# A change to a kernel

A Trainium2 kernel in raw Bass. Each change is traced through the code before it is run; then its result is given, and at the end why.

## The inputs

From the reference program:

~~~python
kernel_name = 'mk_seq_postln_d1_jaxref_r4_c0cd9e'
~~~

The reference program's inputs, by name, type and shape:

~~~text
L0_attn_x: float32 [8, 512, 256]
L0_attn_w_qkv: float32 [768, 256]
L0_attn_w_proj: float32 [256, 256]
L0_attn_q_norm_w: float32 [16]
L0_attn_k_norm_w: float32 [16]
L0_ffn_norm_weight: float32 [256]
L0_ffn_router_w: float32 [8, 256]
L0_ffn_sw1: float32 [256, 1024]
L0_ffn_sb1: float32 [1024]
L0_ffn_sw2: float32 [1024, 256]
L0_ffn_sb2: float32 [256]
L0_ffn_ew1: float32 [8, 256, 1024]
L0_ffn_eb1: float32 [8, 1024]
L0_ffn_ew2: float32 [8, 1024, 256]
L0_ffn_eb2: float32 [8, 256]
~~~

## The kernel

This version passes the check below. Parts that the changes do not touch are left out, as marked.

~~~python
from contextlib import ExitStack
import numpy as np
import concourse.bass as bass
from concourse import mybir
ALU = mybir.AluOpType
ACT = mybir.ActivationFunctionType
AX = mybir.AxisListType
F32 = mybir.dt.float32
F16 = mybir.dt.float16
BF16 = mybir.dt.bfloat16
I32 = mybir.dt.int32
U32 = mybir.dt.uint32
P = 128
NB, T, D = 8, 512, 256
NH, HD = 16, 16
NT = T // P
DC = D // P
NTOK = NB * T
NTILE = NTOK // P
ROPE_THETA = 32.0
RMS_EPS = 1e-6
LN_EPS = 1e-5
FFN_EPS = 1e-8
ATT_SCALE = HD ** -0.5
WS = 16.0
# ... lines 26 to 28 left out
NE, H = 8, 1024
HC = H // P
SHARED = NE
TT = 256
REGION = NTOK + TT
TOPK = 2
N_SHARED = NTOK // TT
N_EARLY = 6
N_LATE = N_SHARED - N_EARLY
N_ROUTED = (TOPK * NTOK) // TT + NE - 1
N_TILES = N_ROUTED + N_LATE
# ... lines 40 to 44 left out
CH = H
# ... lines 46 to 54 left out
def pair(u):
    return slice(2 * u, 2 * u + 2)
# ... lines 57 to 59 left out
NPOS = 20
# ... lines 61 to 68 left out
AV = (6, 11, 16, 21)
# ... lines 70 to 75 left out
XN_ROWS_LAST = (37, 41)
XN = (42, 48)
LG = (52,)
WEIGH = (54,)
# ... lines 80 to 85 stand in the diff
LOAD_XIN = (20,)
LOAD_XT = (-51,)
UNITS = tuple(range(NPOS))
CHUNK_AT = 6
# ... lines 90 to 92 left out
TABLE = NPOS * (NB - 1) + 57
# ... lines 94 to 104 left out
    TR: ((-33, -28, -27, -26), (7, 10, 14, 18)),
}
def position(offsets, c, i):
    if offsets in OPENING and c < 2:
# ... lines 109 to 117 stand in the diff
    return [(c, i) for i in range(len(offsets)) for c in range(NB) if position(offsets, c, i) == g]
CHUNKS = tuple(range(4 * LATE_E)) + tuple(range(4 * NE, N_CHUNKS))
N_RAW = N_CHUNKS - len(CHUNKS)
assert CHUNK_AT + (len(CHUNKS) - 1) * CHUNK_GAP <= EARLY_IN - 7 and len(CHUNKS) % 2 == 0
def rows_due(g):
    return [(c, u) for c in range(NB) for u, off in enumerate(XN_ROWS if c < NB - 2 else XN_ROWS_LAST) if NPOS * c + off == g]
def chunk_due(g):
    return [k for k in range(len(CHUNKS)) if CHUNK_AT + k * CHUNK_GAP == g]
def early_order():
    pieces = [("H", 0, 0), ("H", 0, 1)]
    for m in range(1, N_EARLY):
        pieces += [("H", m, 0), ("H", m, 1), ("O", m - 1, 0), ("O", m - 1, 1)]
    return pieces + [("O", N_EARLY - 1, 0), ("O", N_EARLY - 1, 1)]
EARLY = tuple(zip(EARLY_AT, early_order()))
assert len(EARLY_AT) == 4 * N_EARLY and list(EARLY_AT) == sorted(EARLY_AT) and N_EARLY % 2 == 0
# ... lines 133 to 136 left out
DEEP = 6
SPREAD = ("E0", "L0 E1", "L1 E2", "L2 E3", "L3 E4", "L4 E5", "L5", "L6", "L7", "L8 L9")
assert len(SPREAD) == N_LATE
JOBS = [(int(j[1:]), None) if j[0] == "E" else (N_EARLY + int(j[1:]), N_ROUTED + int(j[1:]))
        for step in SPREAD for j in step.split()]
assert sorted(t for t, _ in JOBS) == list(range(N_SHARED)) and JOBS[-1][1] == N_TILES - 1
def jobs_of(i):
    k = i - N_ROUTED
    lo = sum(len(step.split()) for step in SPREAD[:k])
    return range(lo, lo + len(SPREAD[k].split()))
# ... lines 147 to 162 left out
def bank_order():
    nth = {}
    for bank, kinds in BANKS.items():
        jobs = sorted((position(offsets, c, i), name, c, i) for name, offsets in kinds
# ... lines 167 to 172 left out
def program(nc, a, S, keep):
    with ExitStack() as ctx:
        def sb(name, shape, dt):
            return ctx.enter_context(nc.sbuf_tensor(name, shape, dt))
        def ps(name, cols):
            return ctx.enter_context(nc.psum_tensor(name, [P, cols], F32))
# ... lines 179 to 208 left out
        y0 = sb("y0", [P, NT, D], F32)
# ... lines 210 to 218 left out
        mhalf = keep["mhalf"]
# ... lines 220 to 232 left out
        mv = sb("mv", [P, NT, 2], F32)
        vv = sb("vv", [P, NT, 7], F32)
# ... lines 235 to 241 left out
        pr = sb("pr", [P, NT, 2], F32)
# ... lines 243 to 247 left out
        slots = (ps("slot0", 1024), ps("slot1", 1024))
# ... lines 249 to 252 left out
    with ExitStack() as ctx:
        def sb(name, shape, dt):
            return ctx.enter_context(nc.sbuf_tensor(name, shape, dt))
        def ps(name, cols):
            return ctx.enter_context(nc.psum_tensor(name, [P, cols], F32))
        hf = sb("hf", [P, HC, TT], F32)
        hh = sb("hh", [P, 2, 2, HC, TT], F16)
# ... lines 260 to 267 left out
        with ExitStack() as once:
            def scratch(name, shape, dt):
                return once.enter_context(nc.sbuf_tensor(name, shape, dt))
# ... lines 271 to 298 left out
        acc = [final(1).rearrange("p (j d) -> p j d", j=2) for _ in range(DEEP)]
        res = [final(1).rearrange("p (j d) -> p j d", j=2) for _ in range(DEEP)]
        ob = [final(1).rearrange("p (j d) -> p j d", j=2) for _ in range(DEEP)]
        st = sb("st", [P, DEEP, 2, 6], F32)
        mean_var = sb("mean_var", [P, DEEP, 2, 2], F32)
        var_eps = sb("var_eps", [P, DEEP, 2], F32)
# ... lines 305 to 310 stand in the diff
        ybank = [ps(f"yb{i}", 512) for i in range(2)]
        tr = [ps(f"tr{i}", 512) for i in range(2)]
        def qk_bank(c, t):
            if c == 0:
                return slots[t // 2][:, (t % 2) * 2 * D:(t % 2 + 1) * 2 * D]
# ... lines 316 to 358 left out
        with nc.Block() as block:
# ... lines 360 to 511 left out
            def _(pool):
# ... lines 513 to 540 left out
                pool.tensor_copy(xnh[:, :, :, 2 * D + 1:2 * D + 2].rearrange("p b t o -> p (b t) o"),
                                 line_i[:].unsqueeze(1).broadcast_to([P, 2 * NT, 1])).then_inc(S("tagged"), 1)
                hd2 = HD // 2
                def swap(n):
# ... lines 545 to 552 left out
                    pool.tensor_tensor(r1[:, :, :, 0:hd2], q4[:, :, :, hd2:HD],
                                       stab[:, t, :, 0:hd2].unsqueeze(2).broadcast_to([P, 2, NH, hd2]),
                                       ALU.mult).then_inc(S("swap_done"), 1)
                    pool.tensor_tensor(r1[:, :, :, hd2:HD], q4[:, :, :, 0:hd2],
                                       stab[:, t, :, hd2:HD].unsqueeze(2).broadcast_to([P, 2, NH, hd2]),
                                       ALU.mult).then_inc(S("swap_done"), 1)
# ... lines 559 to 563 left out
                def nat_twice(n):
                    pool.wait_ge(S("nat_lo"), n + 1)
                    q, k = halves_words(n)[:, 0], halves_words(n)[:, 1]
                    pool.tensor_copy(q[:, :, HD:2 * HD], q[:, :, 0:HD]).then_inc(S("nat_ready"), 1)
                    pool.tensor_copy(k[:, :, HD:2 * HD].rearrange("p h (s d) -> p h s d", s=2),
                                     k[:, :, 0:HD].rearrange("p h (s d) -> p h s d", s=2)[:, :, ::-1, :]
# ... lines 570 to 588 stand in the diff
                        if c >= 2:
                            pool.wait_ge(S(f"scattered{c % 2}"), 16 * TOPK * NT * (c // 2))
                        pool.tensor_scalar(xnh[:, c % 2, :, 2 * D], tile_f[:], float(T * c), None, ALU.add
                                           ).then_inc(S("tagged"), 1)
# ... lines 593 to 597 left out
                def known(i):
                    h, par, slot = i // 2, i % 2, i % 4
# ... lines 600 to 607 left out
                    pool.tensor_scalar(moved, second, e_all[:, i:i + 1], float(NTOK), ALU.is_equal, ALU.mult
                                       ).then_inc(S("dest_known"), 1)
                    pool.tensor_tensor(found, number, line, ALU.add).then_inc(S("dest_known"), 1)
                    pool.wait_ge(S("dest_known"), 4 * i + 2)
                    pool.tensor_tensor(found, found, moved, ALU.add).then_inc(S("dest_known"), 1)
                    pool.wait_ge(S("dest_known"), 4 * i + 3)
                    pool.tensor_copy(dest[:, slot, 0:nj], found).then_inc(S("dest_known"), 1)
                def shifted(c, u):
# ... lines 616 to 622 stand in the diff
                        nat_twice(4 * c + t)
                    for c, t in due(QN, g - 1):
                        if c >= 1:
                            nat_high(4 * c + t)
# ... lines 627 to 634 left out
                    for kind, m, q in early_due(g - 1):
                        if kind == "H" and q == 1:
                            if m == 0:
                                pool.wait_ge(S("b2s_in"), 16)
                            if m == N_EARLY - 1:
# ... lines 640 to 642 left out
                            pool.tensor_tensor(rs[:, m % 2], rs[:, m % 2], b2s[:].unsqueeze(1).broadcast_to([P, 2, D]),
                                               ALU.add).then_inc(S("e_biased"), 1)
                steps(step)
                def scatter_output(i):
                    h, par, slot = i // 2, i % 2, i % 4
# ... lines 648 to 650 left out
                    pool.wait_ge(S("y_ready"), N_EARLY + i + 1)
                    for j in range(rows_of(h, par) // P):
                        pool.indirect_dma_start(a["y_tok"], bass.IndirectOffsetOnAxis(ap=dest[:, slot, j:j + 1], axis=0),
                                                yb[:, par, j, :], None).then_inc(S(f"y_scattered{par}"), 16)
                def pre_add(k):
                    pool.wait_ge(S(f"pre_in{k % 2}"), 16 * (k // 2 + 1))
                    pool.tensor_tensor(rs[:, k % 2], rs[:, k % 2], b2s[:].unsqueeze(1).broadcast_to([P, 2, D]),
                                       ALU.add).then_inc(S("pre_added"), 1)
                def root(n):
                    slot = n % DEEP
                    pool.wait_ge(S("f_var"), 2 * n + 2)
                    pool.tensor_tensor(rstd[:, slot, :], var_eps[:, slot, :], mhalf[:], ALU.pow).then_inc(S("f_rstd"), 1)
                    pool.wait_ge(S("f_rstd"), n + 1)
                    pool.tensor_tensor(shift[:, slot, :], rstd[:, slot, :], mean_neg[:, slot, :], ALU.mult
                                       ).then_inc(S("f_shift"), 1)
                for i in range(N_ROUTED):
                    if i + 2 <= R_LAST:
                        known(i + 2)
                    scatter_output(i)
# ... lines 670 to 676 stand in the diff
                nc.scalar.preload_act_table_set("natural_log_exp_and_others")
                w = 3 * D
                act.wait_ge(S("wqkv_in"), 16)
                act.activation(wqkv[:, 0, :, 0:2 * D], stage[:, :, 0:2 * D], ACT.Copy, scale=WS).then_inc(S("w_hi"), 1)
# ... lines 681 to 683 left out
                act.activation(wqkv[:, 0, :, 2 * D:w], stage[:, :, 2 * D:w], ACT.Copy, scale=WS).then_inc(S("w_hi"), 1)
                def split_more():
                    act.activation(wproj[:, 0, :, :], stage[:, :, w:w + D], ACT.Copy, scale=WS).then_inc(S("w_hi"), 1)
                    act.activation(wrout[:, 0, :, :], stage[:, :, w + D:], ACT.Copy, scale=RS).then_inc(S("w_hi"), 1)
                act.wait_ge(S("vst_one"), 1)
                act.wait_ge(S("eps_made"), 1)
                def exps(b, p):
                    g, u = p // 5, p % 5
                    s = 4 * b + g
                    act.wait_ge(S("unit_ready"), 20 * b + p + 1)
                    if u == 0 and s >= 2:
                        act.wait_ge(S("pv_done"), s - 1)
                    pp = prob[:, g % 2]
                    slot = slots[p % 2]
                    r = slice(2 * (u // 2), 2 * (u // 2) + 2)
                    if u in (0, 2):
                        dst, src = pp[:, r, 0:512], slot[:, :].rearrange("p (x q) -> p x q", x=2)
                    elif u in (1, 3):
                        dst, src = pp[:, r, 512:1024], slot[:, :].rearrange("p (x q) -> p x q", x=2)
                    else:
                        dst = pp[:, :, 1024:PW].rearrange("p (i x) q -> p i x q", x=2)
                        src = slot[:, :].rearrange("p (x i q) -> p i x q", x=2, i=2)
                    act.activation(dst, src, ACT.Exp, scale=ATT_SCALE).then_inc(S("exp_done"), 1)
                def attended(c, g):
                    act.wait_ge(S("pv_done"), 4 * c + g + 1)
                    act.activation(raw[:, c % 2, g, :], pv_bank[:, :], ACT.Copy).then_inc(S("pv_free"), 1)
# ... lines 710 to 765 left out
                def early_step(g):
                    if g == EARLY_IN:
                        act.wait_ge(S("tk_done"), NT * NB)
                        act.wait_ge(S("v_done"), 2 * NB)
# ... lines 770 to 772 left out
                    for kind, m, q in early_relu_due(g):
                        if kind == "H":
                            early_hidden(m, q)
                            if q == 1 and m + 2 < N_EARLY:
                                early_x(m + 2)
                    for kind, m, q in early_due(g - 3):
                        if kind == "O" and q == 1:
                            if m == N_EARLY - 1:
                                act.wait_ge(S("tb"), TB_OPS)
                                load_rows(1, 0)
                            act.wait_ge(S("y_ready"), m + 1)
                            act.dma_start(a["resid"][m * TT:(m + 1) * TT, :].rearrange("(j p) d -> p j d", p=P), yb[:, m % 2]
                                          ).then_inc(S(f"y_stored{m % 2}"), 16)
                            if m + 2 < N_EARLY:
# ... lines 787 to 793 stand in the diff
                        copied(c, t)
                    for c, t in due(TR, g):
                        act.wait_ge(S("tq_done"), 4 * c + t + 1)
# ... lines 797 to 808 left out
                    for c, u in due(V, g):
# ... lines 810 to 812 left out
                        act.activation(vst[:, c % 2, pair(u), :, 0:HD],
                                       ma[:, :].rearrange("p (t h d) -> p t h d", t=2, d=HD), ACT.Copy,
                                       scale=1.0 / WS).then_inc(S("ma_free"), 1)
# ... lines 816 to 843 left out
                def hidden(h, par, late=False):
# ... lines 845 to 849 left out
                    act.wait_ge(S("y_done"), m - 1)
                    for c in range(HC):
                        if c % 2 == 0:
                            act.wait_ge(S("h_done"), m * (HC // 2) + c // 2 + 1)
                        bias = b1[:, e * HC + c:e * HC + c + 1] if late else b1[:, bass.ds(e * HC + c, 1)]
                        act.activation(hf[:, c, 0:size], hb[c // 2][:, (c % 2) * TT:(c % 2) * TT + size], ACT.Relu,
                                       bias=bias, scale=1.0 / WS).then_inc(S("relu_done"), 1)
                        if c % (HC // 2) == HC // 2 - 1:
                            cs = slice(c + 1 - HC // 2, c + 1)
                            act.wait_ge(S("relu_done"), m * HC + c + 1)
                            act.activation(hh[:, par, 0, cs, 0:size], hf[:, cs, 0:size], ACT.Copy).then_inc(S("h_hi"), 1)
                    if not isinstance(h, int) and late or isinstance(h, int) and N_ROUTED <= i + 2 < N_TILES:
                        row = (i + 2 + N_EARLY - N_ROUTED) * P
# ... lines 863 to 865 left out
                def step(h, par, i):
                    if i is None or i + 3 <= R_LAST:
                        load_rows(h + 1 + par, 1 - par)
                    hidden(h + par, 1 - par, i == R_LAST)
                def split(h, par):
                    k = h * 2 + (par + 4 * LATE_E - 2)
                    wait_apart(act, S, f"chunk_in{par}", h * 16 + 16 * (len(CHUNKS) // 2))
# ... lines 873 to 884 stand in the diff
                    if i + 1 < N_TILES:
                        hidden((i + 1) // 2, (i + 1) % 2, True)
                    if i > N_ROUTED:
                        for n in jobs_of(i - 1):
                            finish(n)
                for n in jobs_of(N_TILES - 1):
                    finish(n)
            @block.vector
            def _(dve):
                def then(ins, name, count):
                    ins.then_inc(S(name), 1)
                    dve.wait_ge(S(name), count)
# ... lines 897 to 903 left out
                def low(k, dst, lo, hi, scale):
                    dve.wait_ge(S("w_hi"), k + 1)
                    dve.scalar_tensor_tensor(dst[:, 1, :, :], stage[:, :, lo:hi], scale, dst[:, 0, :, :],
                                             ALU.mult, ALU.subtract).then_inc(S("w_lo"), 1)
# ... lines 908 to 955 left out
                    then(dve.tensor_tensor(t0, flat[1], flat[1], ALU.mult), "ry_sq", k)
                    then(dve.scalar_tensor_tensor(t1, flat[0], -0.5, t0, ALU.mult, ALU.mult), "ry_err", k)
                    then(dve.scalar_tensor_tensor(flat[2], t1, 1.5, flat[1], ALU.add, ALU.mult), "rn_done", k)
# ... lines 959 to 970 left out
                def averaged(c, t):
                    bank, free = mb, "mb_free"
# ... lines 973 to 975 left out
                    dve.tensor_tensor(an[:, t % 2, :].rearrange("p (h d) -> p h d", d=HD), o3[:, :, 0:HD],
                                      rcp[:, t, :].unsqueeze(2).broadcast_to([P, NH, HD]),
                                      ALU.mult).then_inc(S(free), 1)
                def split_attended(c, u):
                    for t in (2 * u, 2 * u + 1):
                        dve.wait_ge(S("mb_free"), NTH["nat", c, t] + 1)
                    then(dve.tensor_copy(anh[:, pair(u), 0, :], an[:]), "an_hi", 2 * c + u + 1)
                    then(dve.tensor_tensor(anh[:, pair(u), 1, :], an[:], anh[:, pair(u), 0, :], ALU.subtract),
                         "an_ready", 2 * c + u + 1)
                def added(c, u):
# ... lines 986 to 989 left out
                    dve.scalar_tensor_tensor(y0[:, pair(u), :].rearrange("p t d -> p (t d)"), mb[:, :], 1.0 / WS,
                                             xin[:, pair(u), :].rearrange("p t d -> p (t d)"),
                                             ALU.mult, ALU.add).then_inc(S("mb_free"), 1)
                    dve.wait_ge(S("mb_free"), NTH["proj", c, u] + 1)
                    for t in (2 * u, 2 * u + 1):
                        dve.bn_stats(st6[:, t, :], y0[:, t, :]).then_inc(S("y0_done"), 1)
                    for t in (2 * u, 2 * u + 1):
# ... lines 997 to 1006 stand in the diff
                        dve.wait_ge(S(f"scattered{c % 2}"), 16 * TOPK * NT * (c // 2))
                    for t in (2 * u, 2 * u + 1):
                        dve.wait_ge(S("x1_done"), 4 * c + t + 1)
                        dve.scalar_tensor_tensor(xnf[:, t % 2, :], y0[:, t, :], vv[:, t, 5:6], ffn_nw[:],
                                                 ALU.mult, ALU.mult).then_inc(S("xnf_done"), 1)
                    dve.wait_ge(S("xnf_done"), 4 * c + 2 * u + 2)
                    then(dve.tensor_copy(xnh[:, c % 2, pair(u), 0:D], xnf[:]), "xn_hi", k)
                    then(dve.tensor_tensor(xnh[:, c % 2, pair(u), D:2 * D], xnf[:], xnh[:, c % 2, pair(u), 0:D],
                                           ALU.subtract), "xn_lo", k)
                def chosen(c):
                    dve.wait_ge(S("lg_done"), c + 1)
                    then(dve.tensor_scalar(lg[:].rearrange("p t e -> p (t e)"), mc[:, 0:NT * NE], 1.0 / RS, None, ALU.mult),
# ... lines 1019 to 1030 left out
                    dve.tensor_tensor(mh[:], oh[:, :, 0, :], oh[:, :, 1, :], ALU.add).then_inc(S("mh_ready"), 1)
# ... lines 1032 to 1202 left out
                def then_apart(ins, name, count):
                    ins.then_inc(S(name), 1)
                    wait_apart(dve, S, name, count)
# ... lines 1206 to 1225 left out
                def started(n):
                    i, slot = JOBS[n][1], n % DEEP
                    dve.wait_ge(S(f"res_in{slot}"), 16 * (n // DEEP + 1))
                    if n >= DEEP:
                        dve.wait_ge(S("out_ready"), 2 * (n - DEEP + 1))
                    dve.wait_ge(S("y_done"), N_EARLY + i + 1)
                    dve.scalar_tensor_tensor(acc[slot], ybank[i % 2][:, :].rearrange("p (j d) -> p j d", j=2), 1.0 / WS,
                                             res[slot], ALU.mult, ALU.add).then_inc(S("y_ready"), 1)
                def add_routed(n, nth, base):
                    s, slot = JOBS[n][0], n % DEEP
                    dve.wait_ge(S(f"y_in{slot}"), (n // DEEP + 1) * (TOPK * 16))
                    dve.wait_ge(S(f"res_in{slot}"), 16 * (n // DEEP + 1))
                    if base is acc:
                        dve.wait_ge(S("y_ready"), N_EARLY + JOBS[n][1] + 1)
                    elif n >= DEEP:
                        dve.wait_ge(S("out_ready"), 2 * (n - DEEP + 1))
                    for k in range(TOPK):
                        for j in range(2):
                            col = s * 2 * TOPK + j * TOPK + k
                            dve.scalar_tensor_tensor(acc[slot][:, j, :], yk[slot][:, k, j, :], keep["weights"][:, col:col + 1],
                                                     (base if k == 0 else acc)[slot][:, j, :],
                                                     ALU.mult, ALU.add).then_inc(S("weighted"), 1)
                        dve.wait_ge(S("weighted"), nth * 4 + 2 + 2 * k)
                    dve.sem_inc(S("routed_added"), 1)
                def finish_add(n):
                    i, slot = JOBS[n][1], n % DEEP
                    dve.wait_ge(S("y_done"), N_EARLY + i + 1)
# ... lines 1253 to 1258 stand in the diff
                        dve.bn_stats(st[:, slot, j, :], acc[slot][:, j, :]).then_inc(S("f_st"), 1)
                    for j in range(2):
                        wait_apart(dve, S, "f_st", n * 2 + 1 + j)
                        dve.bn_aggr(mean_var[:, slot, j, :], st[:, slot, j, :]).then_inc(S("f_mv"), 1)
                    dve.wait_ge(S("f_mv"), n * 2 + 2)
                    dve.tensor_scalar(mean_neg[:, slot, :], mean_var[:, slot, :, 0], -1.0, None, ALU.mult
                                      ).then_inc(S("f_var"), 1)
                    dve.tensor_scalar(var_eps[:, slot, :], mean_var[:, slot, :, 1], LN_EPS, None, ALU.add).then_inc(S("f_var"), 1)
                def step(h, par, i):
                    if i is None or i + 2 <= R_LAST:
# ... lines 1269 to 1273 left out
                def split(h, par):
                    k = h * 2 + (par + 4 * LATE_E - 2)
                    wait_apart(dve, S, "chunk_hi", h * 2 + (par + len(CHUNKS) - 1))
                    dve.scalar_tensor_tensor(split_w(k, 1), raw_w(k), WS, split_w(k, 0), ALU.mult, ALU.subtract
# ... lines 1278 to 1326 stand in the diff
                        last = pe.matmul(out, ident_b[:], mask_b[:, 0:diag[0], :], start=False, stop=True, skip_group_check=True)
                    last.then_inc(S("unit_ready"), 1)
                def attended(c, g):
                    s = 4 * c + g
                    pe.wait_ge(S("exp_done"), 5 * (s + 1))
                    if g == 0:
                        pe.wait_ge(S("ma_free"), NTH["v", c, 1] + 1)
                    if s >= 1:
                        pe.wait_ge(S("pv_free"), NTH["av", c, g])
                    for j in range(NT):
                        for r in range(4):
                            last = pe.matmul(pv_bank[32 * r:32 * r + 32, P * j:T],
                                             vst[:, c % 2, j, 4 * g + r, :],
                                             prob[:, g % 2, r, SEG[j]:SEG[j] + T - P * j],
                                             start=(j == 0), stop=(j == NT - 1), skip_group_check=True)
                    last.then_inc(S("pv_done"), 1)
                def product(out, c, t, cols):
                    for n, (x, y, k) in enumerate(sorted(pieces) if c == 0 else pieces):
# ... lines 1345 to 1348 left out
                        last = pe.matmul(out, xTh[:, c % 2, x, k, P * t:P * t + P], wqkv[:, y, k, cols],
                                         start=(n == 0), stop=(n == len(pieces) - 1))
                    return last
                def stacked(c, t):
# ... lines 1353 to 1355 left out
                    for i in range(8):
                        last = pe.transpose(ma[:, 64 * i:64 * i + 64].bitcast(F16),
# ... lines 1358 to 1361 left out
                    for i in range(8):
                        last = pe.transpose(mc[:, 64 * i:64 * i + 64].bitcast(F16),
                                            halves(n)[:, 1, 2 * i:2 * i + 2, :].rearrange("p h d -> p (h d)"), ident_h[:])
                    last.then_inc(S("tk_done"), 1)
                def rows_turned(bank, rows, u):
                    for j in range(2):
                        for k in range(4):
                            i = 64 * (4 * j + k)
                            last = pe.transpose(bank[:, i:i + 64].bitcast(F16),
                                                rows[:, 2 * u + j, P * k:P * k + P], ident_h[:])
                    return last
                def counted():
                    pe.wait_ge(S("msum_done"), NB + 1)
                    pe.wait_ge(S("mc_free"), NTH["rank", NB - 1, 0] + 1)
                    for s in range(NT):
                        last = pe.matmul(mc[:, 64:64 + NE], ones_h[:], msum[:, s, :], start=(s == 0), stop=(s == NT - 1))
                    last.then_inc(S("counted"), 1)
                PIECES = ((0, 0), (0, 1), (1, 0))
                def early_hidden(m, q):
# ... lines 1381 to 1385 left out
                    for hc in range(q * HC // 2, (q + 1) * HC // 2):
# ... lines 1387 to 1389 left out
                        for c in range(DC):
                            for x, w in PIECES:
                                col = c * 2 * CH + w * CH + hc * P
                                last = pe.matmul(hb[hc // 2][:, (hc % 2) * TT:(hc % 2) * TT + TT],
# ... lines 1394 to 1398 left out
                def turn_rows(h, par):
# ... lines 1400 to 1407 left out
                    for k in range(4):
                        for j in range(rows_of(h, par) // P):
                            c = (2 * k + j) * 64
                            last = pe.transpose(tr[par][:, c:c + 64].bitcast(F16), xg[:, par, j, P * k:P * k + P], ident[:])
                    last.then_inc(S("tr_done"), 1)
                def early_output(m, j):
                    if j == 0:
                        pe.wait_ge(S("h_lo"), 2 * (m + 1))
                        if m >= 2:
                            pe.wait_ge(S("y_ready"), m - 1)
                        elif m == 0:
                            pe.wait_ge(S("pv_free"), NTH["av", NB - 1, 3] + 1)
                        else:
                            pe.wait_ge(S("ma_free"), NTH["v", NB - 1, 1] + 1)
                    n = 0
                    for hc in range(HC):
                        for x, w in PIECES:
                            col = (DC + hc * D // CH) * 2 * CH + w * CH + hc * D % CH
                            last = pe.matmul(ybank[m % 2][:, j * D:(j + 1) * D], hh[:, m % 2, x, hc, P * j:P * j + P],
                                             wts_s[:, col:col + D], start=(n == 0), stop=(n == 3 * HC - 1))
                            n += 1
                    if j == 1:
                        last.then_inc(S("y_done"), 1)
                def step(g):
                    for c, p in due(UNITS, g):
# ... lines 1433 to 1441 stand in the diff
                        if c >= 1:
                            pe.wait_ge(S("xT_lo"), c + NT)
                            if c >= 2 or t >= 2:
                                pe.wait_ge(S("ma_free"), NTH["qk", c, t])
                        product(qk_bank(c, t), c, t, slice(0, 2 * D)).then_inc(S("qk_done"), 1)
                    for c, u in due(V, g):
                        pe.wait_ge(S("ma_free"), NTH["v", c, u])
                        pe.wait_ge(S("w_hi"), 2)
                        for j in range(2):
                            last = product(ma[:, j * D:(j + 1) * D], c, 2 * u + j, slice(2 * D, 3 * D))
                        last.then_inc(S("v_done"), 1)
                    for c, t in due(NAT, g):
# ... lines 1454 to 1456 left out
                        for q in range(4):
                            last = pe.transpose(mb[:, P * q:P * q + P], raw[:, c % 2, q, P * t:P * t + P], ident_f[:])
                        last.then_inc(S("nat_done"), 1)
# ... lines 1460 to 1463 left out
                    for c, u in due(PROJ, g):
# ... lines 1465 to 1467 left out
                        for j in range(2):
                            for n, (x, y, k) in enumerate(pieces):
                                last = pe.matmul(mb[:, j * D:(j + 1) * D], aT[:, u, j, x * DC + k, :], wproj[:, y, k, :],
                                                 start=(n == 0), stop=(n == len(pieces) - 1))
                        last.then_inc(S("proj_done"), 1)
# ... lines 1473 to 1476 left out
                    for c, _ in due(LG, g):
                        pe.wait_ge(S("mc_free"), max(NTH["lg", c, 0], NTH["xn", c, 1] + 1))
                        four = [(x, y, k) for k in range(DC) for x in range(2) for y in range(2)]
                        for t in range(NT):
                            for n, (x, y, k) in enumerate(four):
                                last = pe.matmul(mc[:, t * NE:(t + 1) * NE], xnT[:, t // 2, x * DC + k, t % 2, :], wrout[:, y, k, :],
                                                 start=(n == 0), stop=(n == len(four) - 1))
                        last.then_inc(S("lg_done"), 1)
                    for c, _ in due(RANK, g):
# ... lines 1486 to 1492 left out
                                      start=False, stop=False, skip_group_check=True)
                        for i in range(NT):
                            last = pe.matmul(mc[:, 0:NT * NE].rearrange("p (t e) -> p t e", e=NE), ones_h[:],
# ... lines 1496 to 1501 stand in the diff
                        else:
                            if m == N_EARLY - 1 and q == 1:
                                turn_rows(0, 0)
# ... lines 1505 to 1507 left out
                            if m == N_EARLY - 1 and q == 1:
# ... lines 1509 to 1512 left out
                def weights(e, chunk, w, col, n):
                    if e is None:
                        return wts_s[:, chunk * 2 * CH + w * CH + col:chunk * 2 * CH + w * CH + col + n]
                    return wts[:, bass.ds(e * EW + (chunk * 2 * CH + w * CH + col), n)]
# ... lines 1517 to 1519 left out
                def hidden_product(h, par, e, k):
                    hc, n = divmod(k, DC * len(PIECES))
                    c, (x, w) = n // len(PIECES), PIECES[n % len(PIECES)]
                    size = rows_of(h, par)
                    if hc % 2 == 0 and n == 0:
                        pe.wait_ge(S("relu_done"), (N_EARLY + h * 2 + par - 1) * HC + hc + 2)
                    ins = pe.matmul(hb[hc // 2][:, (hc % 2) * TT:(hc % 2) * TT + size],
                                    weights(e, c, w, hc * P, P), xgT[:, par, x * DC + c, 0:size],
                                    start=(n == 0), stop=(n == DC * len(PIECES) - 1))
                    if hc % 2 and n == DC * len(PIECES) - 1:
                        ins.then_inc(S("h_done"), 1)
                def output_product(h, par, e, k):
                    i = h * 2 + par
                    j, n = divmod(k, HC * len(PIECES))
                    hc, (x, w) = n // len(PIECES), PIECES[n % len(PIECES)]
                    if k == 0:
                        pe.wait_ge(S("h_lo"), (N_EARLY + i) * 2 + 1)
# ... lines 1537 to 1547 stand in the diff
                        e = None
                        pe.wait_ge(S(f"x_in{par}"), (h - first(par) + N_EARLY // 2 + 1) * 16)
                    else:
                        e = expert_of(i)
# ... lines 1552 to 1555 left out
                def output(h, par, e):
                    for k in range(rows_of(h, par) // P * HC * len(PIECES)):
                        output_product(h, par, e, k)
                def addresses(e_in, e_out, hc, n_out):
                    for c in range(DC):
                        for w in range(2):
                            pe.lower_ap(weights(e_in, c, w, hc * P, P), for_matmul_weights=True)
# ... lines 1563 to 1600 left out
def layer(nc, a):
    with ExitStack() as ctx:
        named = {}
        def S(name):
            if name not in named:
                named[name] = ctx.enter_context(nc.semaphore(name))
            return named[name]
        keep = {
            "slots": ctx.enter_context(nc.sbuf_tensor("keep_slots", [P, 2 * NTILE], F32)),
            "weights": ctx.enter_context(nc.sbuf_tensor("keep_weights", [P, 2 * NTILE], F32)),
            "msum": ctx.enter_context(nc.sbuf_tensor("keep_msum", [P, NT, NE], F16)),
            "tab": ctx.enter_context(nc.sbuf_tensor("keep_tab", [1, 2, N_ROUTED], I32)),
            "ends": ctx.enter_context(nc.sbuf_tensor("keep_ends", [1, NE], I32)),
            "mhalf": ctx.enter_context(nc.sbuf_tensor("keep_mhalf", [P, 2], F32)),
            "ident": ctx.enter_context(nc.sbuf_tensor("keep_ident", [P, P], F16)),
# ... lines 1616 to 1651 left out
~~~

## The check

Each version is built for the chip and then run in the instruction-level simulator with its race detector on. The run must end, and the outputs must be finite and agree with the reference within bounds. A version can fail by a data race, a semaphore race, a deadlock, NaN or inf, wrong values, a read of memory that it has not written, or a refusal by the build. The simulator fills memory that was never written with NaN and refuses most reads of bytes that still belong to an earlier tile. The race detector takes semaphore waits and drains, with what follows from them, as order. Queue order serves between TensorE's matmuls and transposes, except in the row-tile case below; on another engine it does not order a compute instruction's write after an earlier compute instruction's read, whatever the distance. It also counts as data races, when nothing orders them, two engines on one PSUM bank and 32-partition quadrant, reads included; two matmuls from different row tiles of one tiling mode into one bank and quadrant; and two Pool instructions in which different Q7 cores both read or both write the same 16 partitions, the cores being counted from each operand's start partition. A wait on an engine's compute instruction covers its earlier compute instructions. Most reads of SBUF or PSUM bytes last written under another tensor's name are refused, padding included.

## Change 1, to the kernel above

~~~diff
--- before.py
+++ after.py
@@ -80,6 +80,8 @@
 RANK = (56,)
 SCATTER = (58, 59, 61, 63)
 SCATTER_2 = (64, 66, 67, 68)
+SPACED = (58, 60, 62, 66)
+SPACED_2 = (67, 68, 70, 72)
 STORE = (39, 43)
 STORE_XT = (43, 49)
 SPLIT_X = (-33,)
@@ -109,9 +111,9 @@
         return OPENING[offsets][c][i]
     return NPOS * c + offsets[i]
 def dispatch_position(c, t, k):
-    if k == 0:
-        return NPOS * c + SCATTER[t]
-    return NPOS * c + (SCATTER_2[t] if c < NB - 1 else SCATTER[-1])
+    if c >= NB - 2:
+        return NPOS * c + (SCATTER[t] if k == 0 else SCATTER_2[t] if c < NB - 1 else SCATTER[-1])
+    return NPOS * c + (SPACED if k == 0 else SPACED_2)[t]
 DISPATCHED = sorted(((c, t, k) for c in range(NB) for t in range(len(SCATTER)) for k in range(TOPK)),
                     key=lambda job: (dispatch_position(*job), job[0], job[2], job[1]))
 def due(offsets, g):
@@ -305,6 +307,9 @@
         rstd = sb("rstd_f", [P, DEEP, 2], F32)
         shift = sb("shift_f", [P, DEEP, 2], F32)
         mean_neg = sb("mean_neg_f", [P, DEEP, 2], F32)
+        root_ln = sb("root_ln", [P, 2], F32)
+        root_0 = sb("root_0", [P, 2], F32)
+        root_nt = sb("root_nt", [P, 2, 2], F32)
         tab = keep["tab"]
         ident = keep["ident"]
         hb = [ps(f"hb{i}", 512) for i in range(4)]
@@ -570,19 +575,13 @@
                                      ).then_inc(S("nat_ready"), 1)
                 def norms(c, u):
                     k = 2 * c + u + 1
-                    v = [vv[:, pair(u), i] for i in range(6)]
                     pool.wait_ge(S("var_ready"), k)
-                    pool.tensor_tensor(v[1], v[0], mhalf[:], ALU.pow).then_inc(S("norm_steps"), 1)
-                    pool.wait_ge(S("norm_steps"), 4 * k - 3)
+                    pool.tensor_tensor(vv[:, pair(u), 4:6], vv[:, pair(u), 0:2],
+                                       mhalf[:].unsqueeze(1).broadcast_to([P, 2, 2]), ALU.pow).then_inc(S("norms_ready"), 1)
+                    pool.wait_ge(S("norms_ready"), k)
                     pool.wait_ge(S("mean_neg"), k)
-                    pool.tensor_tensor(vv[:, pair(u), 6], v[1], mv[:, pair(u), 0], ALU.mult).then_inc(S("shift_made"), 1)
-                    pool.tensor_tensor(v[2], v[1], v[1], ALU.mult).then_inc(S("norm_steps"), 1)
-                    pool.wait_ge(S("norm_steps"), 4 * k - 2)
-                    pool.tensor_tensor(v[3], v[2], mv[:, pair(u), 1], ALU.mult).then_inc(S("norm_steps"), 1)
-                    pool.wait_ge(S("norm_steps"), 4 * k - 1)
-                    pool.tensor_scalar(v[4], v[3], FFN_EPS, None, ALU.add).then_inc(S("norm_steps"), 1)
-                    pool.wait_ge(S("norm_steps"), 4 * k)
-                    pool.tensor_tensor(v[5], v[4], mhalf[:], ALU.pow).then_inc(S("norms_ready"), 1)
+                    pool.tensor_tensor(vv[:, pair(u), 6], vv[:, pair(u), 4], mv[:, pair(u), 0], ALU.mult
+                                       ).then_inc(S("shift_made"), 1)
                 def scatter(c, t, k):
                     if k == 0 and t == 0:
                         pool.wait_ge(S("slots_ready"), c + 1)
@@ -616,7 +615,7 @@
                     for t in (2 * u, 2 * u + 1):
                         pool.wait_ge(S("norms_ready"), 2 * c + u + 1)
                         pool.wait_ge(S("shift_made"), 2 * c + u + 1)
-                        pool.tensor_scalar(y0[:, t, :], y0[:, t, :], vv[:, t, 1:2], vv[:, t, 6:7], ALU.mult, ALU.add
+                        pool.tensor_scalar(y0[:, t, :], y0[:, t, :], vv[:, t, 4:5], vv[:, t, 6:7], ALU.mult, ALU.add
                                            ).then_inc(S("x1_done"), 1)
                 def step(g):
                     for c, t in due(QN, g - 3):
@@ -670,7 +669,7 @@
                     if i % 4 == 3:
                         pre_add(i // 4)
                 pre_add(N_LATE - 1)
-                for n in range(N_SHARED):
+                for n in range(N_SHARED - 1):
                     root(n)
             @block.scalar
             def _(act):
@@ -787,7 +786,9 @@
                                 early_rest(m + 2)
                 def step(g):
                     for c, p in due(UNITS, g):
-                        exps(c, p)
+                        if p % 2 == 0:
+                            exps(c, p)
+                            exps(c, p + 1)
                     for c, i in due(AV, g - 1):
                         attended(c, i)
                     for c, t in due(QK, g):
@@ -873,12 +874,20 @@
                     wait_apart(act, S, "chunk_lo", h * 2 + (par + len(CHUNKS) - 2))
                     act.activation(split_w(k, 0), raw_w(k), ACT.Copy, scale=WS).then_inc(S("chunk_hi"), 1)
                 routed_split(act, step, split)
+                def last_root():
+                    slot = (N_SHARED - 1) % DEEP
+                    act.wait_ge(S("f_var"), 2 * N_SHARED - 1)
+                    act.activation(root_ln[:], var_eps[:, slot, :], ACT.Ln).then_inc(S("ln_done"), 1)
+                    act.wait_ge(S("ln_done"), 2 * NB + 1)
+                    act.activation(root_0[:], root_ln[:], ACT.Exp, scale=-0.5).then_inc(S("ry_ready"), 1)
                 def finish(n):
                     slot = n % DEEP
+                    if n == N_SHARED - 1:
+                        last_root()
                     act.wait_ge(S("f_shift"), n + 1)
                     if n >= DEEP:
                         act.wait_ge(S(f"out_stored{slot}"), 16 * (n // DEEP))
-                    for j in range(2):
+                    for j in range(2 if n < N_SHARED - 1 else 1):
                         act.activation(ob[slot][:, j, :], acc[slot][:, j, :], ACT.Identity, bias=shift[:, slot, j:j + 1],
                                        scale=rstd[:, slot, j:j + 1]).then_inc(S("out_ready"), 1)
                 for i in range(N_ROUTED, N_TILES):
@@ -997,10 +1006,17 @@
                         dve.wait_ge(S("y0_done"), 4 * c + t + 1)
                         dve.bn_aggr(mv[:, t, :], st6[:, t, :]).then_inc(S("mv_done"), 1)
                     dve.wait_ge(S("mv_done"), 4 * c + 2 * u + 2)
+                    k = 2 * c + u + 1
                     dve.tensor_scalar(vv[:, pair(u), 0], mv[:, pair(u), 1], LN_EPS, None, ALU.add
-                                      ).then_inc(S("var_ready"), 1)
+                                      ).then_inc(S("var_steps"), 1)
                     dve.tensor_scalar(mv[:, pair(u), 0], mv[:, pair(u), 0], -1.0, None, ALU.mult
                                       ).then_inc(S("mean_neg"), 1)
+                    dve.wait_ge(S("var_steps"), 3 * k - 2)
+                    then(dve.reciprocal(vv[:, pair(u), 2], vv[:, pair(u), 0]), "var_steps", 3 * k - 1)
+                    then(dve.tensor_tensor(vv[:, pair(u), 3], vv[:, pair(u), 2], mv[:, pair(u), 1], ALU.mult),
+                         "var_steps", 3 * k)
+                    dve.tensor_scalar(vv[:, pair(u), 1], vv[:, pair(u), 3], FFN_EPS, None, ALU.add
+                                      ).then_inc(S("var_ready"), 1)
                 def normalised(c, u):
                     k = 2 * c + u + 1
                     if c >= 2:
@@ -1253,6 +1269,24 @@
                     flat = acc[slot].rearrange("p j d -> p (j d)")
                     then_apart(dve.scalar_tensor_tensor(flat, ybank[i % 2][:, :], 1.0 / WS, flat, ALU.mult, ALU.add),
                                "y_ready", N_EARLY + i + 1)
+                def last_half(j):
+                    n = N_SHARED - 1
+                    i, slot = JOBS[n][1], n % DEEP
+                    if j == 0:
+                        dve.wait_ge(S("y_half"), 1)
+                    else:
+                        dve.wait_ge(S("y_done"), N_EARLY + i + 1)
+                    then_apart(dve.scalar_tensor_tensor(acc[slot][:, j, :], (ybank[i % 2], tr[1])[j][:, 0:D], 1.0 / WS,
+                                                        acc[slot][:, j, :], ALU.mult, ALU.add), "y_ready", N_EARLY + i + 1 + j)
+                    then_apart(dve.bn_stats(st[:, slot, j, :], acc[slot][:, j, :]), "f_st", n * 2 + 1 + j)
+                    dve.bn_aggr(mean_var[:, slot, j, :], st[:, slot, j, :]).then_inc(S("f_mv"), 1)
+                def last_moments():
+                    n = N_SHARED - 1
+                    slot = n % DEEP
+                    dve.wait_ge(S("f_mv"), n * 2 + 2)
+                    dve.tensor_scalar(var_eps[:, slot, :], mean_var[:, slot, :, 1], LN_EPS, None, ALU.add).then_inc(S("f_var"), 1)
+                    dve.tensor_scalar(mean_neg[:, slot, :], mean_var[:, slot, :, 0], -1.0, None, ALU.mult
+                                      ).then_inc(S("f_var"), 1)
                 def measured(n):
                     slot = n % DEEP
                     for j in range(2):
@@ -1278,49 +1312,73 @@
                                              ).then_inc(S("experts_in"), 4)
                     wait_apart(dve, S, "experts_in", h * 8 + (4 * par + 16 * LATE_E - 4))
                     dve.sem_inc(S("chunk_lo"), 1)
+                def last_refined():
+                    slot = (N_SHARED - 1) % DEEP
+                    dve.wait_ge(S("ry_ready"), 2 * NB + 1)
+                    then(dve.tensor_tensor(root_nt[:, 0], root_0[:], root_0[:], ALU.mult), "ry_sq", 2 * NB + 1)
+                    then(dve.scalar_tensor_tensor(root_nt[:, 1], var_eps[:, slot, :], -0.5, root_nt[:, 0],
+                                                  ALU.mult, ALU.mult), "ry_err", 2 * NB + 1)
+                    then(dve.scalar_tensor_tensor(rstd[:, slot, :], root_nt[:, 1], 1.5, root_0[:], ALU.add, ALU.mult),
+                         "rn_done", 2 * NB + 1)
+                    dve.wait_ge(S("f_shift"), N_SHARED - 1)
+                    then(dve.tensor_tensor(shift[:, slot, :], rstd[:, slot, :], mean_neg[:, slot, :], ALU.mult),
+                         "f_shift", N_SHARED)
+                    dve.wait_ge(S(f"out_stored{slot}"), 16 * ((N_SHARED - 1) // DEEP))
+                    dve.tensor_scalar(ob[slot][:, 1, :], acc[slot][:, 1, :], rstd[:, slot, 1:2], shift[:, slot, 1:2],
+                                      ALU.mult, ALU.add).then_inc(S("out_ready"), 1)
                 routed_split(dve, step, split)
+                last = N_SHARED - 1
                 for i in range(N_ROUTED, N_TILES):
-                    last = N_SHARED - 1
-                    if i + 1 == N_TILES - 1:
-                        add_routed(last, last - len(jobs_of(i)) - len(jobs_of(i + 1)) + 1, res)
+                    if i + 3 == N_TILES:
+                        add_routed(last - 1, last - 3, res)
+                    if i + 2 == N_TILES:
+                        add_routed(last, last - 1, res)
                     if i + 1 < N_TILES:
                         split_hidden((i + 1) // 2, (i + 1) % 2)
                     for n in jobs_of(i):
-                        if n != last:
-                            add_routed(n, n + (i + 1 >= N_TILES - 1), acc if JOBS[n][1] is not None else res)
-                        else:
-                            finish_add(n)
+                        if n == last:
+                            last_half(0)
+                            last_half(1)
+                            last_moments()
+                            continue
+                        if n < last - 1:
+                            add_routed(n, n + (i + 3 >= N_TILES) + (i + 2 >= N_TILES), acc if JOBS[n][1] is not None else res)
                         measured(n)
-                    if i < N_TILES - 1:
+                    if i + 2 == N_TILES:
+                        finish_add(last - 1)
+                    elif i + 1 < N_TILES:
                         started(job_of(i))
+                last_refined()
             @block.tensor
             def _(pe):
                 pe.wait_ge(S("w_hi"), 1)
                 pe.wait_ge(S("xT_hi"), 1)
                 pe.wait_ge(S("const_ready"), 2)
                 pieces = [(x, y, c) for c in range(DC) for x, y in ((0, 0), (0, 1), (1, 0))]
+                def blocks(p):
+                    g, u = p // 5, p % 5
+                    if u in (0, 2):
+                        return [(2 * g + u // 2, 0, 0)], (1, slice(0, P))
+                    if u in (1, 3):
+                        return [(2 * g + u // 2, 3, 0), (2 * g + u // 2, 1, P)], (2, slice(0, 2 * P))
+                    return [(2 * g, 2, 0), (2 * g + 1, 2, 256)], (2, slice(0, 512))
                 def scores(b, p):
-                    g, u = p // 5, p % 5
                     par = b % 2
                     i = 20 * b + p
                     if i >= 2:
                         pe.wait_ge(S("exp_done"), i - 1)
                     slot = slots[p % 2]
-                    if u in (0, 2):
-                        jobs, diag = [(2 * g + u // 2, 0, 0)], (1, slice(0, P))
-                    elif u in (1, 3):
-                        jobs, diag = [(2 * g + u // 2, 3, 0), (2 * g + u // 2, 1, P)], (2, slice(0, 2 * P))
-                    else:
-                        jobs, diag = [(2 * g, 2, 0), (2 * g + 1, 2, 256)], (2, slice(0, 512))
-                    for n, (pr, j, col) in enumerate(jobs):
+                    for n, (pr, j, col) in enumerate(blocks(p)[0]):
                         for x in range(2):
                             rows = slice(64 * x, 64 * x + 64)
                             pe.matmul(slot[:, 512 * x + col:512 * x + col + T - P * j],
                                       stk[rows, par, 1, pr, P * j:P * j + P],
                                       stk[rows, par, 0, pr, P * j:T], start=(n == 0), stop=False, skip_group_check=True)
+                def masked(p):
+                    slot, diag = slots[p % 2], blocks(p)[1]
                     for x in range(2):
                         out = slot[:, 512 * x:512 * x + 512][:, diag[1]]
-                        if u == 4:
+                        if p % 5 == 4:
                             out = out.rearrange("p (i q) -> p i q", i=2)[:, :, 0:P]
                         else:
                             out = out.rearrange("p (i q) -> p i q", q=P)
@@ -1433,9 +1491,11 @@
                         if p == 0:
                             pe.wait_ge(S("ma_free"), NTH["tq", c, NT - 1] + 1)
                             pe.wait_ge(S("mc_free"), NTH["tk", c, NT - 1] + 1)
-                        scores(c, p)
-                    for c, i in due(AV, g):
-                        attended(c, i)
+                        if p % 2 == 0:
+                            for k in (p, p + 1):
+                                scores(c, k)
+                            for k in (p, p + 1):
+                                masked(k)
                     for c, t in due(TR, g):
                         stacked(c, t)
                     for c, t in due(QK, g):
@@ -1496,6 +1556,8 @@
                                              msum[:, i, :].unsqueeze(1).broadcast_to([P, NT, NE]),
                                              start=False, stop=(i == NT - 1), skip_group_check=True)
                         last.then_inc(S("rank_done"), 1)
+                    for c, i in due(AV, g):
+                        attended(c, i)
                     for kind, m, q in early_due(g):
                         if kind == "H":
                             early_hidden(m, q)
@@ -1537,11 +1599,16 @@
                         pe.wait_ge(S("y_ready"), N_EARLY + i - 1)
                     if j == 0 and n == HC // 2 * len(PIECES):
                         pe.wait_ge(S("h_lo"), (N_EARLY + i + 1) * 2)
-                    ins = pe.matmul(ybank[par][:, j * D:(j + 1) * D], hh[:, par, x, hc, P * j:P * j + P],
+                    bank = ybank[par][:, j * D:(j + 1) * D]
+                    if isinstance(h, int) and i == N_TILES - 1 and j == 1:
+                        bank = tr[1][:, 0:D]
+                    ins = pe.matmul(bank, hh[:, par, x, hc, P * j:P * j + P],
                                     weights(e, DC + hc * D // CH, w, hc * D % CH, D),
                                     start=(n == 0), stop=(n == HC * len(PIECES) - 1))
                     if (j + 1) * P == rows_of(h, par) and n == HC * len(PIECES) - 1:
                         ins.then_inc(S("y_done"), 1)
+                    elif isinstance(h, int) and i == N_TILES - 1 and n == HC * len(PIECES) - 1:
+                        ins.then_inc(S("y_half"), 1)
                 def hidden(h, par, late=False):
                     i = h * 2 + par
                     if late:
~~~

### Trace

**Step 1, the hunks in order.**
- `SPACED`, `SPACED_2`, `dispatch_position`: new Pool scatter positions for chunks 0 to 5.
- `root_ln`, `root_0`, `root_nt`: 8 + 8 + 16 bytes per partition.
- `norms`, `shifted`, `added`: part of the variance chain moves to DVE. `vv` columns 1 and 4 change roles, `norm_steps` goes and `var_steps` comes.
- Pool `root`: stops at job 14.
- ACT `exps` and PE `scores`/`masked`: units run in pairs. `attended` moves later in the PE step.
- `last_root`, `last_refined`, `finish`: the root of job 15 uses ACT and DVE, and half 1 of its output is written by DVE.
- `last_half`, `last_moments`, the DVE tail loop: job 14 is routed early, and job 15 is read in halves from `ybank[0]` and `tr[1]`, with a new semaphore `y_half`.
- `output_product`: the last tile's second half goes to `tr[1]`.

**Step 2, dispatch.** For c=0, k=0 sits at 58, 60, 62, 66 and k=1 at 67, 68, 70, 72. Chunk 1 starts at 78. Does the wait `scattered{c%2} >= 16*TOPK*NT*(c//2)` ever stand ahead of its own scatters on Pool? For c=2 it stands at position 98, needing the eight scatters of c=0, issued by 72. For c=5 the last is 172, and c=6 starts at 178. DVE's `normalised` for c=7 comes no earlier than 140+37=177, after 172. `XN_ROWS` for smaller c is left out. The index preparation inside the scatter is also left out. The next RANK is at 20c+76, after 72.

**Step 3, variance chain.** DVE writes column 0 = var+eps, column 2 = 1/column 0, column 3 = column 2 × var, column 1 = column 3 + FFN_EPS. Pool raises columns 0:2 to -0.5 into 4:6. Formerly column 1 squared was 1/(var+eps), so the math agrees. `shifted` reads 4:5, `normalised` reads 5:6. Shapes: `vv[:, pair(u), 4:6]` is [P,2,2], and `mhalf` is broadcast to [P,2,2].

**Step 4, its counts.** For k=1 `var_steps` reaches 1, 2, 3, with waits at 3k-2=1, 3k-1=2 and 3k=3. For k=2 they are 4, 5, 6, and for k=16 they are 46, 47, 48. `var_ready` rises once per k, after column 1, and covers the earlier column 0. `mean_neg` is still waited for. Could DVE overwrite columns 0 to 3 while Pool still reads them for the previous chunk? `normalised(c,u)` waits `x1_done`, which follows Pool's `norms`, and precedes the next chunk's `added` as far as positions show. Waits on `norm_steps` in unprinted lines cannot be checked.

**Step 5, unit pairs.** At p=0 PE runs `scores` 0 and 1, then `masked` 0 and 1. `scores(p+1)` waits `exp_done >= 20b+p`, that is, exps through p-1, done in ACT's step p-2. So no cycle. At p=18 the wait for 19 needs exps through 17, ACT step 16. Each slot has two banks, and each starts with `start=(n == 0)`. The masks come afterwards with `start=False`, and the other slot's starts clear other banks only. The two row tiles x=0 and x=1 write different banks, as `512 * x` shows. `unit_ready` is still raised once per unit in order.

Slot 1 is now written at step 0 for c=0, where `qk_bank` had used it for t=2,3. The p==0 waits on `tq` and `tk` for t=3 follow the reading of all those products.

**Step 6, prob buffers.** `exps` of p=15 moves to step 14 and waits `pv_done >= 4c+2`, produced by AV offset 11. p=5 moves to step 4 and needs group 3 of chunk c-1, at offset 1. Both are earlier on PE. `attended(c,0)` at 6 needs five exps, issued by ACT step 4. ACT's `attended` uses `g - 1`, so AV at the end of PE step g-1 still precedes it. AV remains ahead of `early_due`, where `early_output(0)` takes its bank.

**Step 7, job numbering.** N_ROUTED=39, N_TILES=49. `jobs_of`: 39→0, 40→1,2, ... 44→9,10, 45→11, 46→12, 47→13, 48→14,15. At i=46, `add_routed(14, 12)`: jobs 0 to 11 are twelve earlier ones, correct. Job 12 gets 13. At i=47, job 15 gets 14 and job 13 gets 13+2=15. All `weighted` waits match. Job 14 waits `out_ready >= 18`: jobs 0 to 8, finished by ACT at i=44. Job 15 waits 20, through job 9, at ACT i=45. Their roots need `f_var` 18 and 20, from DVE steps 43 and 44. The gathers for `y_in` are not printed; needing slots of jobs 8 and 9, nothing visible makes them late.

**Step 8, y_ready and banks.** `started(13)` brings 53, `finish_add(14)` 54, `last_half` 55 and 56, as N_EARLY+i+1+j says. `finish_add(14)` waits for tile 47's `y_done`, as the removed `started(14)` did. Its addend in `acc[2]` was settled by the last `weighted` wait. Does DVE read a bank PE is writing? `y_half` rises at the last j=0 matmul. PE then writes `tr[1]` while DVE reads `ybank[0]`, separate banks. Half 1 waits `y_done`. PE entered `ybank[0]` after `y_ready >= 53`, tile 46 read. `tr[1]` was last turned for routed tile 37, since late tiles wait `x_in`, and its readers preceded tile 37's hidden products. `isinstance(h, int)` keeps the loop tiles out.

**Step 9, moments.** `measured(14)` leaves `f_st` 30, then 31 and 32. `f_mv` ends at 32. `f_var` is 30 before `last_moments`; 31 is `var_eps`, exactly what `last_root` awaits. Is `mean_neg` (32) ordered before DVE reads it for `shift`? The wait after `ry_sq` covers the earlier DVE instruction, so yes. Ln lies in the preloaded natural-log-exp set; the Trainium skill names that set as holding both. Newton: `(−0.5·v·y²+1.5)·y`, correct. The counts 2*NB+1 for `ln_done`, `ry_ready`, `ry_sq` rest on 2*NB earlier increments, only partly printed.

**Step 10, shared semaphores.** `f_shift`: DVE waits 15 before making 16, so `finish(14)` cannot be met by DVE's increment. `out_ready`: DVE's increment needs `ry_ready`, made after ACT's `ln_done` wait, which covers `finish(14)`. So 30 is complete first. The two increments to 31 and 32 are unordered, harmless to a wait for 32. A store waiting for 31 alone would break, but the store lines are left out. `rstd` and `shift` slot 3 were last read by `finish(9)`, covered by `out_ready >= 20`. `ob[3]` is covered by `out_stored3 >= 32`, jobs 3 and 9.

**Step 11, weighing.** No printed line gives a fault. The riskiest new access is DVE's read of `ybank[0]` during PE's second half, closed by `bank = tr[1][:, 0:D]` and `y_half`. What remains open includes the unseen store wait on `out_ready` and the unseen counts behind 2*NB+1. The forecast is that this version should pass.

Verdict before the run: it passes the check (chance of passing: 77 in 100).

### Result

The version passed the check. It also gave the right result on a Trainium2 chip.

## Why change 1 passed

A near version failed with a data race:

~~~text
PsumBankConflict: PSUM bank conflict (core 0): DVE READ(yb0) and the earlier PE WRITE(yb0) both use PSUM bank 4, partitions 0-31, and nothing orders them: the earlier instruction is PE instruction #8536 and engine DVE is only synchronized with PE instructions through #8513.
Prior Instruction I-19170 :  PE Matmult out=[dt.float32@yb0_set+256:[[512, 128], [1, 256]]] in=[dt.float16@wts_s_set+7936:[[8192, 128], [1, 256]], dt.float16@hh_set+1920:[[8192, 128], [1, 128]]] start_tensor_calc=False stop_tensor_calc=False tile_size=(128, 128) tile_position=(0, 0) 
[cut]
~~~

From that version to this one:

~~~diff
--- before.py
+++ after.py
@@ -1277,5 +1277,5 @@
                     else:
                         dve.wait_ge(S("y_done"), N_EARLY + i + 1)
-                    then_apart(dve.scalar_tensor_tensor(acc[slot][:, j, :], ybank[i % 2][:, j * D:(j + 1) * D], 1.0 / WS,
+                    then_apart(dve.scalar_tensor_tensor(acc[slot][:, j, :], (ybank[i % 2], tr[1])[j][:, 0:D], 1.0 / WS,
                                                         acc[slot][:, j, :], ALU.mult, ALU.add), "y_ready", N_EARLY + i + 1 + j)
                     then_apart(dve.bn_stats(st[:, slot, j, :], acc[slot][:, j, :]), "f_st", n * 2 + 1 + j)
@@ -1600,5 +1600,8 @@
                     if j == 0 and n == HC // 2 * len(PIECES):
                         pe.wait_ge(S("h_lo"), (N_EARLY + i + 1) * 2)
-                    ins = pe.matmul(ybank[par][:, j * D:(j + 1) * D], hh[:, par, x, hc, P * j:P * j + P],
+                    bank = ybank[par][:, j * D:(j + 1) * D]
+                    if isinstance(h, int) and i == N_TILES - 1 and j == 1:
+                        bank = tr[1][:, 0:D]
+                    ins = pe.matmul(bank, hh[:, par, x, hc, P * j:P * j + P],
                                     weights(e, DC + hc * D // CH, w, hc * D % CH, D),
                                     start=(n == 0), stop=(n == HC * len(PIECES) - 1))
~~~

The easiest break is the last tile, whose output is now consumed in halves. For `i = 48`, `par = 0`, PE raises `y_half` after the last j=0 matmul and goes straight on to the j=1 matmuls. DVE, released by `y_half`, reads half 0 in `ybank[0]` at that time. The line that keeps this legal is `bank = tr[1][:, 0:D]`. DVE matches it with `(ybank[i % 2], tr[1])[j][:, 0:D]` and waits for `y_done` before half 1.

The near version kept both halves in `ybank[0]`. Its message shows a DVE read of `yb0` against PE #8536, which writes `yb0_set+256`, the second half's columns. DVE is synchronized only through #8513, 23 instructions earlier; likely that is the `y_half` matmul, and the read is `last_half(0)`. The columns are disjoint, yet the bank and partitions 0-31 are shared.

The rule comes from the check's statement, the message and the Trainium skill's PSUM page: two engines may not use one bank and quadrant unordered, whatever the columns, and on trn2 this raises `PSUM_COLLISION`. The near version on a chip was not run. `tr[1]` is free, since late tiles take their rows through `x_in` and the last turn into it was for routed tile 37.

The trace in hindsight. The forecast was right. Step 8 decided it: it asked whether DVE reads a bank that PE is writing, and closed that with the separate banks and `y_ready >= 53`. Recounted: 39 routed tiles of 49; `weighted` bases 12, 13, 14, 15 for jobs 14, 12, 15, 13; `y_ready` 53 to 56; `f_var` 31 for `last_root`. Step 2 left the scatter's index preparation open, step 4 unprinted `norm_steps` waits, step 7 the gathers, step 9 the earlier increments behind `2*NB+1`, and step 10 the store's wait on `out_ready`. The pass shows that none of these fails under the check; the separate chip run gave the right result, which does not prove every order there.

To carry over. When a change lets one engine read the first half of a matmul result while TensorE computes the second, check that the halves lie in different PSUM banks or 32-partition quadrants, because a semaphore between the halves orders only the first; then check who last used the new bank.
